# A change to a kernel

A Trainium2 kernel in raw Bass. Each change is traced through the code before it is run; then its result is given, and at the end why.

## The reference

~~~python
import numpy as np
import jax
import jax.numpy as jnp
def _softmax(x, axis=-1):
    return jax.nn.softmax(x, axis=axis)
def _gelu(x):
    return jax.nn.gelu(x, approximate=True)
def _silu(x):
    return jax.nn.silu(x)
def _sigmoid(x):
    return jax.nn.sigmoid(x)
def _layernorm(x, axis=-1, eps=1e-05):
    m = jnp.mean(x, axis=axis, keepdims=True)
    v = jnp.var(x, axis=axis, keepdims=True)
    return (x - m) / jnp.sqrt(v + eps)
def _scatter_add(tgt, idx, src, axis=0):
    return tgt.at[idx].add(src)
def _segment_sum(src, seg, n):
    return jax.ops.segment_sum(src, seg, n)
kernel_name = 'mk_adj_resnorm_d1_adj_r2_2c1de7'
def setup_inputs(seed: int=0):
    np.random.seed(seed)
    _w = jnp.asarray
    def _rec_inputs():
        import jax
        import jax.numpy as jnp
        _gk = jax.random.key(seed)
        x = -0.000929 + 1 * jax.random.normal(jax.random.fold_in(_gk, 1), (8192, 128), jnp.float32)
        _a = jax.random.bernoulli(jax.random.fold_in(_gk, 2), 0.000244141, (8192, 8192))
        _a = jnp.logical_or(_a, jnp.eye(8192, dtype=bool))
        _af = _a.astype(jnp.float32)
        _af = _af * jax.random.uniform(jax.random.fold_in(_gk, 3), (8192, 8192), jnp.float32, 0.05, 1)
        adj = _af
        return (x, adj)
    x, adj = _rec_inputs()
    def _L0_gnn_setup():
        import jax, jax.numpy as jnp
        import numpy as np
        N = 4096
        F_IN = 128
        F_OUT = 128
        key = jax.random.key(seed)
        k1, k2, k3, k4 = jax.random.split(key, 4)
        x = jax.random.normal(k1, (N, F_IN), dtype=jnp.float32)
        adjacency = jax.random.uniform(k2, (N, N), dtype=jnp.float32)
        W = jax.random.normal(k3, (F_OUT, F_IN), dtype=jnp.float32) * (1.0 / np.sqrt(F_IN))
        b = jax.random.normal(k4, (F_OUT,), dtype=jnp.float32) * 0.01
        return {'x': x, 'adjacency': adjacency, 'W': W, 'b': b}
    _L0_gnn_all = _L0_gnn_setup()
    _L0_gnn_in = {k: v for k, v in _L0_gnn_all.items() if k in ('W', 'b')}
    del _L0_gnn_all
    return {'x': x, 'adj': adj, 'L0_gnn_W': _L0_gnn_in['W'], 'L0_gnn_b': _L0_gnn_in['b']}
def reference(x, adj, L0_gnn_W, L0_gnn_b):
    import jax
    import jax.numpy as jnp
    def _L0_gnn_ref(x, adjacency, W, b):
        import jax, jax.numpy as jnp
        import numpy as np
        N = 4096
        F_IN = 128
        F_OUT = 128
        a_hat = adjacency + jnp.eye(adjacency.shape[0], dtype=adjacency.dtype)
        dinv = jnp.sum(a_hat, axis=1) ** (-0.5)
        a_norm = dinv[:, None] * a_hat * dinv[None, :]
        support = x @ W.T + b
        return a_norm @ support
    x = _layernorm(x + _L0_gnn_ref(x, adj, L0_gnn_W, L0_gnn_b), axis=-1)
    return x
_drawn_inputs = setup_inputs
def setup_inputs(seed=0):
    import zlib
    import numpy as np
    out = dict(_drawn_inputs(seed))
    spreads = {}
    factors = {'L0_gnn_b': 6.437}
    for name, (base, spread) in spreads.items():
        noise = np.random.default_rng([zlib.crc32(name.encode()), seed]).standard_normal(out[name].shape)
        drawn = base * np.exp(spread * noise) if base else spread * noise
        out[name] = jnp.asarray(drawn.astype(out[name].dtype))
    for name, factor in factors.items():
        out[name] = (out[name] * factor).astype(out[name].dtype)
    return out
~~~

## The kernel

This version passes the check below. Lines that stand in the diff are not repeated here, as marked.

~~~python
from contextlib import ExitStack
# ... lines 2 to 7 stand in the diff
P = 128
T = 4
CH = T * P
U = 4
# ... lines 12 to 17 stand in the diff
    looped = trips if trips > 1 else 0
    return ([(first, looped)] if looped else []) + [(k, 0) for k in range(first + looped * U, end)]
def each(eng, spans, body):
    for base, trips in spans:
        if trips:
            with eng.Fori(0, trips) as q:
                for i in range(base, base + U):
                    body(i, q)
        else:
            body(base, 0)
def resnorm_gnn(nc, x, adj, W, b, out):
    N, F = x.shape
    G = N // CH
    assert F == P and tuple(adj.shape) == (N, N) and N % CH == 0 and G > 2 * U
    LAST = G - 1
    def unit_row(g):
        return g * g
    def unit_d(g):
        return g * g + g
    def unit_c(g):
        return g * g + g + 1
    def l_before(g):
        return g * (g - 1) // 2
    def summed_before(g):
        return g * (g + 1) // 2
    def r_count(g):
        return G - 1 - g
    def r_before(g):
        return sum(r_count(h) for h in range(g))
    x_g = x.rearrange("(g t p) f -> g p t f", p=P, t=T)
    out_g = out.rearrange("(g t p) f -> g p t f", p=P, t=T)
    def group(ap, g):
        return ap[g] if isinstance(g, int) else ap[bass.ds(g, 1)].rearrange("a p t f -> (a p) t f")
# ... lines 51 to 58 stand in the diff
            return ctx.enter_context(nc.psum_tensor(name, [P, n, CH], F32))
        ring = sb("ring", [P, RING, T, CH])
# ... lines 61 to 69 stand in the diff
        dinv = sb("dinv", [P, G, T])
        neg_half = sb("neg_half", [P, T])
        ident = sb("ident", [P, P])
        w_rows = sb("w_rows", [P, F])
        w_t = sb("w_t", [P, F])
        ones = sb("ones", [1, P])
        bias = sb("bias", [1, F])
        x_rows = sb("x_rows", [P, 2, T, F])
        x_t = sb("x_t", [P, 2, CH])
# ... lines 79 to 85 stand in the diff
        half_var = sb("half_var", [P, T])
        var_eps = sb("var_eps", [P, T])
        neg_mean = sb("neg_mean", [P, T])
        rstd = sb("rstd", [P, FIN, T])
        shift = sb("shift", [P, FIN, T])
        y_out = sb("y_out", [P, 2, T, F])
        ps_t = bank("ps_t", T)
        ps_row = bank("ps_row", 1)
        ps_col = bank("ps_col", 2)
        ps_fin = bank("ps_fin", 1)
        const_in = sem("const_in")
        x_in = [sem(f"x_in{k}") for k in range(2)]
        ring_in = [sem(f"ring_in{k}") for k in range(RING)]
        r_in = [sem(f"r_in{k}") for k in range(RRING)]
        res_in = [sem(f"res_in{k}") for k in range(FIN)]
        stored = [sem(f"stored{k}") for k in range(2)]
        zeroed = sem("zeroed")
        const_set = sem("const_set")
        wt_done = sem("wt_done")
        wt_copied = sem("wt_copied")
        xt_done = sem("xt_done")
        xt_copied = sem("xt_copied")
# ... lines 108 to 129 stand in the diff
        def ring_at(s0, i):
            return (s0 + i) % RING
        def ring_landed(eng, s0, i, q):
            eng.wait_ge(ring_in[ring_at(s0, i)], (q + ((s0 + i) // RING + 1)) * 16)
        def r_landed(eng, n0, i, q):
            eng.wait_ge(r_in[(n0 + i) % RRING], (q + ((n0 + i) // RRING + 1)) * 16)
        @block.sync
# ... lines 137 to 143 stand in the diff
                sp.dma_start(ring[:, slot], chunk(g, c)).then_inc(ring_in[slot], 16)
            def load_ld(g):
                def body(i, q):
                    n = summed_before(g) + (i - RING + 1 if i >= RING else 0)
                    need = q * U + n if i >= RING else n
                    load_ring(g, q * U + i, unit_row(g), i, q, need)
                return body
            def load_c(g):
                def body(i, q):
                    load_ring(q * U + i, g, unit_c(g), i, q, summed_before(g) + min(max(g + 2 + i - RING, 0), g + 1))
                return body
            def load_r(g):
# ... lines 156 to 162 stand in the diff
            sp.dma_start(w_rows[:], W).then_inc(const_in, 16)
            sp.dma_start(bias[:], b.rearrange("(a f) -> a f", a=1)).then_inc(const_in, 16)
            load_ld(0)(0, 0)
            each(sp, [(k, 0) for k in range(RRING)] + runs(RRING, r_count(0)), load_r(0))
            for g in range(G):
                if g > 0:
                    each(sp, [(k, 0) for k in range(1, min(g, RING))] + runs(RING, g), load_ld(g))
                    load_ld(g)(g, 0)
                both = min(g, r_count(g + 1)) if g < LAST else 0
                peeled = min(g, RING)
                each(sp, [(k, 0) for k in range(min(both, RING))] + runs(RING, both),
                     lambda i, q: (load_c(g)(i, q), load_r(g + 1)(i, q)))
                each(sp, [(k, 0) for k in range(both, peeled)] + runs(max(both, peeled), g), load_c(g))
                if g < LAST:
                    load_ld(g + 1)(0, 0)
                    each(sp, runs(both, r_count(g + 1)), load_r(g + 1))
        @block.gpsimd
        def _(pool):
            nc.gpsimd.memset(ident[:], 0.0).then_inc(zeroed, 1)
            nc.gpsimd.memset(ones[:], 1.0).then_inc(const_set, 1)
            nc.gpsimd.memset(neg_half[:], -0.5).then_inc(const_set, 1)
            pool.wait_ge(zeroed, 1)
            nc.gpsimd.affine_select(out=ident[:], in_=ident[:], compare_op=ALU.not_equal, fill=1.0, base=0,
# ... lines 186 to 207 stand in the diff
                    pool.wait_ge(normed, e - FIN + 1)
                if e >= 1:
                    pool.wait_ge(scale_ready, e)
                nc.gpsimd.tensor_scalar(neg_mean[:], halves[:, slot, 0], -0.5, None, ALU.mult).then_inc(pool_step, 1)
                nc.gpsimd.tensor_scalar(half_var[:], halves[:, slot, 2], 1.0 / F, EPS, ALU.mult, ALU.add)\
                  .then_inc(pool_step, 1)
                nc.gpsimd.tensor_tensor(diff_sq[:], halves[:, slot, 1], halves[:, slot, 1], ALU.mult)\
                  .then_inc(pool_step, 1)
                pool.wait_ge(pool_step, 6 * e + 3)
                nc.gpsimd.tensor_scalar(diff_var[:], diff_sq[:], 0.25, None, ALU.mult).then_inc(pool_step, 1)
                pool.wait_ge(pool_step, 6 * e + 4)
                nc.gpsimd.tensor_tensor(var_eps[:], diff_var[:], half_var[:], ALU.add).then_inc(pool_step, 1)
                pool.wait_ge(pool_step, 6 * e + 5)
# ... lines 221 to 226 stand in the diff
                act.dma_start(x_rows[:, slot], group(x_g, q * U + i)).then_inc(x_in[slot], 16)
            load_x(0, 0, 0)
            load_x(1, 0, 1)
            act.wait_ge(wt_done, 1)
            nc.scalar.copy(w_t[:], ps_fin[:, 0, 0:F]).then_inc(wt_copied, 1)
            def copy_support(i, q, more):
                slot = i % 2
                act.wait_ge(xt_done, q * U + i + 1)
                if i >= 2:
                    act.wait_ge(sup_done, q * U + (i - 1))
                nc.scalar.copy(x_t[:, slot], ps_t[:, slot]).then_inc(xt_copied, 1)
                if more:
                    load_x(i + 2, q, slot)
                act.wait_ge(sup_done, q * U + i + 1)
                nc.scalar.copy(support[:, bass.ds(q * U + i, 1)].rearrange("p a t f -> p (a t f)"),
                               ps_t[:, 2 + slot]).then_inc(sup_copied, 1)
# ... lines 243 to 268 stand in the diff
                slot = i % FIN
                act.dma_start(x_res[:, slot], group(x_g, fin_row(i, q))).then_inc(res_in[slot], 16)
            def norm(i, q, more):
                slot = i % FIN
                act.wait_ge(scale_ready, q * U + i + 1)
                if i >= 2:
                    act.wait_ge(stored[i % 2], (q * (U // 2) + (i - 2) // 2 + 1) * 16)
                for t in range(T):
                    done = nc.scalar.activation(y_out[:, i % 2, t], z[:, slot, t], ACT.Identity,
                                                bias=shift[:, slot, t:t + 1], scale=rstd[:, slot, t:t + 1])
                done.then_inc(normed, 1)
                if more:
                    load_res(i + FIN, q)
                act.wait_ge(normed, q * U + i + 1)
                act.dma_start(group(out_g, fin_row(i, q)), y_out[:, i % 2]).then_inc(stored[i % 2], 16)
# ... lines 284 to 318 stand in the diff
                    dve.wait_ge(mm_done, (q * U + (unit_c(g) + i + 1)) * T)
                    rows = y_acc[:, bass.ds(q * U + i, 1)].rearrange("p a c -> p (a c)")
                    to = rows if g < LAST else y_last[:, (i + 1) % 2]
# ... lines 322 to 391 stand in the diff
            pe.wait_ge(const_set, 3)
            nc.tensor.transpose(ps_fin[:, 0, 0:F], w_rows[:], ident[:]).then_inc(wt_done, 1)
            def turn_x(i, q):
                slot = i % 2
                pe.wait_ge(x_in[slot], (q * (U // 2) + (i // 2 + 1)) * 16)
                if i >= 2:
                    pe.wait_ge(xt_copied, q * U + (i - 1))
                for t in range(T):
                    done = nc.tensor.transpose(ps_t[:, slot, t * P:(t + 1) * P], x_rows[:, slot, t], ident[:])
                done.then_inc(xt_done, 1)
            def mul_x(i, q):
                slot = i % 2
                pe.wait_ge(xt_copied, q * U + i + 1)
                if i >= 2:
                    pe.wait_ge(sup_copied, q * U + (i - 1))
                for t in range(T):
                    to = ps_t[:, 2 + slot, t * F:(t + 1) * F]
                    nc.tensor.matmul(to, x_t[:, slot, t * P:(t + 1) * P], w_t[:], start=True, stop=False)
                    done = nc.tensor.matmul(to, ones[:], bias[:], start=False, stop=True)
                done.then_inc(sup_done, 1)
            turn_x(0, 0)
            pe.wait_ge(wt_copied, 1)
            each(pe, [(0, 0)] + [(k, 0) for k in range(1, 3)] + runs(3, G - 1),
                 lambda i, q: (turn_x(i + 1, q), mul_x(i, q)))
            mul_x(G - 1, 0)
            pe.wait_ge(sup_copied, G)
            def turn(s0, i, q, j):
                if j == 0:
                    ring_landed(pe, s0, i, q)
                slot = ring_at(s0, i)
                for t in range(T):
# ... lines 423 to 464 stand in the diff
                e = q * U + i
                if i == 0:
# ... lines 467 to 473 stand in the diff
                done.then_inc(y_turned, 1)
            each(pe, [(0, 0)] + runs(1, LAST - 1), lambda i, q: (unit_of_c(LAST)(i, q), turn_back(i, q)))
            unit_of_c(LAST, False)(LAST - 1, 0)
            turn_back(LAST - 1, 0)
            turn_back(LAST, 0)
_INS = ['x', 'adj', 'L0_gnn_W', 'L0_gnn_b']
def kernel(**inputs):
    import numpy as _np
    import concourse.bacc as _bacc
    from concourse import mybir as _mybir
    from concourse.bass_utils import run_bass_kernel_spmd as _run
    nc = _bacc.Bacc("TRN2", target_bir_lowering=False, num_devices=1)
    arrays, args = {}, []
    for name in _INS:
        a = _np.ascontiguousarray(inputs[name])
        arrays[f"in_{name}_dram"] = a
        args.append(nc.dram_tensor(f"in_{name}_dram", a.shape, _mybir.dt.from_np(a.dtype), kind="ExternalInput").ap())
    x = arrays["in_x_dram"]
    args.append(nc.dram_tensor("out_0_dram", x.shape, _mybir.dt.from_np(x.dtype), kind="ExternalOutput").ap())
    resnorm_gnn(nc, *args)
    r = _run(nc, [arrays], core_ids=[0])
    return r.results[0]["out_0_dram"]
~~~

## The check

Each version is built for the chip and then run in the instruction-level simulator with its race detector on. The run must end, and the outputs must be finite and agree with the reference within bounds. A version can fail by a data race, a semaphore race, a deadlock, NaN or inf, wrong values, a read of memory that it has not written, or a refusal by the build. The simulator fills memory that was never written with NaN and refuses most reads of bytes that still belong to an earlier tile.

## Change 1, to the kernel above

~~~diff
--- before.py
+++ after.py
@@ -2,6 +2,8 @@
 import concourse.bass as bass
 from concourse import mybir
 F32 = mybir.dt.float32
+F32R = mybir.dt.float32r
+BF16 = mybir.dt.bfloat16
 ALU = mybir.AluOpType
 ACT = mybir.ActivationFunctionType
 AX_X = mybir.AxisListType.X
@@ -12,6 +14,7 @@
 RING = U
 RRING = U
 FIN = 4
+V = 1
 EPS = 1e-5
 def runs(first, end):
     trips = max(end - first, 0) // U
@@ -51,8 +54,8 @@
     def chunk(g, c):
         return adj[bass.ds(g * CH, CH), bass.ds(c * CH, CH)].rearrange("(t p) c -> p t c", p=P)
     with ExitStack() as ctx:
-        def sb(name, shape):
-            return ctx.enter_context(nc.sbuf_tensor(name, shape, F32))
+        def sb(name, shape, dtype=F32):
+            return ctx.enter_context(nc.sbuf_tensor(name, shape, dtype))
         def sem(name):
             return ctx.enter_context(nc.semaphore(name))
         def bank(name, n):
@@ -61,9 +64,13 @@
         r_ring = sb("r_ring", [P, RRING, T, CH])
         support = sb("support", [P, G, T, F])
         y_acc = sb("y_acc", [P, G, CH])
-        a_t = sb("a_t", [P, T, CH])
-        l_stage = sb("l_stage", [P, 2, T, F])
-        d_stage = sb("d_stage", [P, 2, T, F])
+        a_hi = sb("a_hi", [P, T, CH], F32R)
+        a_lo = sb("a_lo", [P, T, CH], F32R)
+        l_hi = sb("l_hi", [P, 2, T, F], F32R)
+        l_lo = sb("l_lo", [P, 2, T, F], F32R)
+        d_hi = sb("d_hi", [P, 2, T, F], F32R)
+        d_lo = sb("d_lo", [P, 2, T, F], F32R)
+        unused = sb("unused", [P, T - V, CH], BF16)
         part = sb("part", [P, 2, T, G])
         row_sum = sb("row_sum", [P, 2, T])
         deg = sb("deg", [P, G, T])
@@ -79,7 +86,7 @@
         y_last = sb("y_last", [P, 2, CH])
         x_res = sb("x_res", [P, FIN, T, F])
         z = sb("z", [P, FIN, T, F])
-        stats = sb("stats", [P, T, 6])
+        stats = sb("stats", [P, 2, T, 6])
         halves = sb("halves", [P, FIN, 3, T])
         diff_sq = sb("diff_sq", [P, T])
         diff_var = sb("diff_var", [P, T])
@@ -108,22 +115,30 @@
         sup_done = sem("sup_done")
         sup_copied = sem("sup_copied")
         trans_done = sem("trans_done")
-        evac_done = sem("evac_done")
+        hi_done = sem("hi_done")
+        lo_done = sem("lo_done")
         mm_done = sem("mm_done")
-        ld_summed = sem("ld_summed")
-        r_summed = sem("r_summed")
+        ld_sum_v = sem("ld_sum_v")
+        ld_sum_a = sem("ld_sum_a")
+        r_sum_v = sem("r_sum_v")
+        r_sum_a = sem("r_sum_a")
         row_summed = sem("row_summed")
         deg_ready = sem("deg_ready")
         dinv_ready = sem("dinv_ready")
         ds_ready = sem("ds_ready")
-        ds_saved = sem("ds_saved")
-        l_staged = sem("l_staged")
+        d_hi_ready = sem("d_hi_ready")
+        d_lo_ready = sem("d_lo_ready")
+        l_hi_ready = sem("l_hi_ready")
+        l_lo_ready = sem("l_lo_ready")
         row_saved = sem("row_saved")
         col_added = sem("col_added")
         y_turned = sem("y_turned")
-        fin_step = sem("fin_step")
+        y_read = sem("y_read")
+        pool_step = sem("pool_step")
+        z_scaled = sem("z_scaled")
+        z_ready = sem("z_ready")
+        stats_step = sem("stats_step")
         stats_ready = sem("stats_ready")
-        pool_step = sem("pool_step")
         scale_ready = sem("scale_ready")
         normed = sem("normed")
         block = ctx.enter_context(nc.Block())
@@ -137,7 +152,8 @@
         def _(sp):
             def load_ring(g, c, s0, i, q, summed):
                 if not isinstance(summed, int) or summed > 0:
-                    sp.wait_ge(ld_summed, summed)
+                    sp.wait_ge(ld_sum_v, summed)
+                    sp.wait_ge(ld_sum_a, summed)
                 if s0 + i >= RING:
                     sp.wait_ge(trans_done, (q * U + (s0 + i - RING + 1)) * T)
                 slot = ring_at(s0, i)
@@ -156,7 +172,8 @@
                 def body(i, q):
                     n0 = r_before(g)
                     if n0 + i >= RRING:
-                        sp.wait_ge(r_summed, q * U + (n0 + i - RRING + 1))
+                        sp.wait_ge(r_sum_v, q * U + (n0 + i - RRING + 1))
+                        sp.wait_ge(r_sum_a, q * U + (n0 + i - RRING + 1))
                     slot = (n0 + i) % RRING
                     sp.dma_start(r_ring[:, slot], chunk(g, q * U + (i + g + 1))).then_inc(r_in[slot], 16)
                 return body
@@ -186,22 +203,30 @@
                                     pattern=[[-1, P]], channel_multiplier=1).then_inc(const_set, 1)
             pool.wait_ge(const_set, 3)
             for g in range(G):
-                def stage(i, q):
-                    if i < 2:
-                        if g > 1:
-                            pool.wait_ge(mm_done, unit_d(g - 1) * T)
-                        pool.wait_ge(ds_saved, g)
-                    else:
-                        pool.wait_ge(mm_done, (q * U + (unit_row(g) + i - 1)) * T)
-                    nc.gpsimd.tensor_copy(l_stage[:, (l_before(g) + i) % 2],
-                                          support[:, bass.ds(q * U + i, 1)].rearrange("p a t f -> p (a t) f"))\
-                      .then_inc(l_staged, 1)
-                each(pool, [(k, 0) for k in range(min(g, 2))] + runs(2, g), stage)
+                def stage_lo(i, q):
+                    slot = (l_before(g) + i) % 2
+                    pool.wait_ge(l_hi_ready, q * U + (l_before(g) + i + 1))
+                    nc.gpsimd.tensor_tensor(l_lo[:, slot],
+                                            support[:, bass.ds(q * U + i, 1)].rearrange("p a t f -> p (a t) f"),
+                                            l_hi[:, slot].bitcast(F32), ALU.subtract).then_inc(l_lo_ready, 1)
+                each(pool, runs(0, g), stage_lo)
                 pool.wait_ge(deg_ready, g + 1)
                 nc.gpsimd.tensor_tensor(dinv[:, g], deg[:, g], neg_half[:], ALU.pow).then_inc(dinv_ready, 1)
-                pool.wait_ge(ds_ready, g + 1)
-                nc.gpsimd.tensor_copy(support[:, g], d_stage[:, g % 2]).then_inc(ds_saved, 1)
-            for e in range(G):
+                pool.wait_ge(dinv_ready, g + 1)
+                if g == 0:
+                    pool.wait_ge(sup_copied, G)
+                nc.gpsimd.tensor_tensor(support[:, g], support[:, g],
+                                        dinv[:, g].unsqueeze(2).to_broadcast([P, T, F]), ALU.mult)\
+                  .then_inc(ds_ready, 1)
+            def add_x(e):
+                row, slot = (e - 1) % G, e % FIN
+                pool.wait_ge(y_read, e + 1)
+                nc.gpsimd.tensor_tensor(z[:, slot], z[:, slot], dinv[:, row].unsqueeze(2).to_broadcast([P, T, F]),
+                                        ALU.mult).then_inc(z_scaled, 1)
+                pool.wait_ge(z_scaled, e + 1)
+                pool.wait_ge(res_in[slot], (e // FIN + 1) * 16)
+                nc.gpsimd.tensor_tensor(z[:, slot], z[:, slot], x_res[:, slot], ALU.add).then_inc(z_ready, 1)
+            def scale(e):
                 slot = e % FIN
                 pool.wait_ge(stats_ready, e + 1)
                 if e >= FIN:
@@ -221,6 +246,11 @@
                 nc.gpsimd.tensor_tensor(rstd[:, slot], var_eps[:], neg_half[:], ALU.pow).then_inc(pool_step, 1)
                 pool.wait_ge(pool_step, 6 * e + 6)
                 nc.gpsimd.tensor_tensor(shift[:, slot], neg_mean[:], rstd[:, slot], ALU.mult).then_inc(scale_ready, 1)
+            for e in range(G):
+                add_x(e)
+                if e >= 1:
+                    scale(e - 1)
+            scale(G - 1)
         @block.scalar
         def _(act):
             def load_x(i, q, slot):
@@ -243,26 +273,82 @@
             each(act, [(0, 0), (1, 0)] + runs(2, G - 2), lambda i, q: copy_support(i, q, True))
             copy_support(G - 2, 0, False)
             copy_support(G - 1, 0, False)
+            def part_at(g, c, t):
+                return part[:, g % 2, t, bass.ds(c, 1)]
+            def sum_share(chunk_in, g, c, summed, before, q):
+                if not isinstance(before, int) or before > 0:
+                    act.wait_ge(summed, before)
+                for t in range(V, T):
+                    done = nc.scalar.activation(unused[:, t - V], chunk_in[:, t], ACT.Copy,
+                                                accum_out=part_at(g, c, t))
+                done.then_inc(summed, 1)
+            def sum_ld(g, i, q):
+                ring_landed(act, unit_row(g), i, q)
+                other = r_before(g + 1)
+                if other:
+                    act.wait_ge(r_sum_a, other)
+                sum_share(ring[:, ring_at(unit_row(g), i)], g, q * U + i, ld_sum_a, q * U + (summed_before(g) + i), q)
+            def sum_r(g):
+                def body(i, q):
+                    n0 = r_before(g)
+                    r_landed(act, n0, i, q)
+                    if g > 0:
+                        act.wait_ge(ld_sum_a, summed_before(g))
+                    sum_share(r_ring[:, (n0 + i) % RRING], g, q * U + (i + g + 1), r_sum_a, q * U + (n0 + i), q)
+                return body
+            def stage_hi(g, i, q):
+                if i + l_before(g) >= 2:
+                    last = (unit_row(g) + i - 1) if i >= 2 else unit_d(g - 1)
+                    act.wait_ge(mm_done, (q * U + last) * T)
+                if i == 0:
+                    act.wait_ge(ds_ready, g)
+                nc.scalar.copy(l_hi[:, (l_before(g) + i) % 2],
+                               support[:, bass.ds(q * U + i, 1)].rearrange("p a t f -> p (a t) f"))\
+                  .then_inc(l_hi_ready, 1)
             def evac(s0, i, q, j):
                 act.wait_ge(trans_done, (q * U + (s0 + i)) * T + (j + 1))
                 if s0 + i >= 1:
                     act.wait_ge(mm_done, (q * U + (s0 + i - 1)) * T + (j + 1))
-                nc.scalar.copy(a_t[:, j], ps_t[:, j]).then_inc(evac_done, 1)
-            def unit(s0, i, q, more=True):
+                nc.scalar.copy(a_hi[:, j], ps_t[:, j]).then_inc(hi_done, 1)
+            def unit(s0, i, q, more=True, between=None):
                 evac(s0, i, q, 2)
                 evac(s0, i, q, 3)
+                if between:
+                    between()
                 if more:
                     evac(s0, i + 1, q, 0)
                     evac(s0, i + 1, q, 1)
+            def unit_l(g):
+                def body(i, q):
+                    sum_ld(g, i + 1, q)
+                    unit(unit_row(g), i, q, True, lambda: stage_hi(g, i + 1, q))
+                return body
+            def split_ds(g):
+                act.wait_ge(ds_ready, g + 1)
+                if g >= 2:
+                    act.wait_ge(mm_done, unit_row(g - 1) * T)
+                nc.scalar.copy(d_hi[:, g % 2], support[:, g]).then_inc(d_hi_ready, 1)
+            each(act, runs(0, r_count(0)), sum_r(0))
             evac(0, 0, 0, 0)
             evac(0, 0, 0, 1)
             for g in range(G):
-                each(act, runs(0, g), lambda i, q: unit(unit_row(g), i, q))
+                if g == 0:
+                    sum_ld(0, 0, 0)
+                else:
+                    sum_ld(g, 0, 0)
+                    stage_hi(g, 0, 0)
+                    each(act, runs(0, g - 1), unit_l(g))
+                    sum_ld(g, g, 0)
+                    unit(unit_row(g), g - 1, 0)
+                split_ds(g)
                 unit(unit_d(g), 0, 0)
                 act.wait_ge(mm_done, (unit_d(g) + 1) * T)
                 nc.scalar.copy(y_acc[:, g] if g < LAST else y_last[:, 0], ps_row[:, 0]).then_inc(row_saved, 1)
                 if g < LAST:
-                    each(act, runs(0, g), lambda i, q: unit(unit_c(g), i, q))
+                    both = min(g, r_count(g + 1))
+                    each(act, runs(0, both), lambda i, q: (unit(unit_c(g), i, q), sum_r(g + 1)(i, q)))
+                    each(act, runs(both, g), lambda i, q: unit(unit_c(g), i, q))
+                    each(act, runs(both, r_count(g + 1)), sum_r(g + 1))
             def fin_row(i, q):
                 return LAST if (isinstance(q, int) and i == 0) else q * U + (i - 1)
             def load_res(i, q):
@@ -284,35 +370,64 @@
             for e in range(FIN):
                 load_res(e, 0)
             s0 = unit_c(LAST)
-            for k in range(4):
+            LAG = 3
+            for k in range(LAG + 2):
                 unit(s0, k, 0)
-                if k >= 2:
-                    norm(k - 2, 0, True)
-            each(act, runs(4, LAST - 3),
-                 lambda i, q: (unit(s0, i, q), norm(i - 2, q, True)))
-            for k in range(LAST - 3, LAST):
+                if k >= LAG:
+                    norm(k - LAG, 0, True)
+            tail = G - FIN + LAG
+            each(act, runs(LAG + 2, tail),
+                 lambda i, q: (unit(s0, i, q), norm(i - LAG, q, True)))
+            for k in range(tail, LAST):
                 unit(s0, k, 0, k < LAST - 1)
-                norm(k - 2, 0, k - 2 + FIN < G)
-            for e in range(LAST - 2, G):
-                norm(e, 0, False)
+                norm(k - LAG, 0, False)
+            for e in range(max(LAST, tail) - LAG, G):
+                norm(e, 0, e + FIN < G)
             act.wait_ge(stored[0], G // 2 * 16)
             act.wait_ge(stored[1], G // 2 * 16)
         @block.vector
         def _(dve):
-            def sum_ld(g):
-                def body(i, q):
-                    ring_landed(dve, unit_row(g), i, q)
-                    nc.vector.tensor_reduce(part[:, g % 2, :, bass.ds(q * U + i, 1)].rearrange("p t a -> p (t a)"),
-                                            ring[:, ring_at(unit_row(g), i)], AX_X, ALU.add).then_inc(ld_summed, 1)
-                return body
+            def sum_ld(g, i, q):
+                ring_landed(dve, unit_row(g), i, q)
+                nc.vector.tensor_reduce(part[:, g % 2, 0:V, bass.ds(q * U + i, 1)].rearrange("p t a -> p (t a)"),
+                                        ring[:, ring_at(unit_row(g), i), 0:V], AX_X, ALU.add).then_inc(ld_sum_v, 1)
             def sum_r(g):
                 def body(i, q):
                     n0 = r_before(g)
                     r_landed(dve, n0, i, q)
                     nc.vector.tensor_reduce(
-                        part[:, g % 2, :, bass.ds(q * U + (i + g + 1), 1)].rearrange("p t a -> p (t a)"),
-                        r_ring[:, (n0 + i) % RRING], AX_X, ALU.add).then_inc(r_summed, 1)
-                return body
+                        part[:, g % 2, 0:V, bass.ds(q * U + (i + g + 1), 1)].rearrange("p t a -> p (t a)"),
+                        r_ring[:, (n0 + i) % RRING, 0:V], AX_X, ALU.add).then_inc(r_sum_v, 1)
+                return body
+            def lo(s0, i, q, j):
+                dve.wait_ge(hi_done, (q * U + (s0 + i)) * T + (j + 1))
+                nc.vector.tensor_tensor(a_lo[:, j], ps_t[:, j], a_hi[:, j].bitcast(F32), ALU.subtract)\
+                  .then_inc(lo_done, 1)
+            def unit(s0, i, q, more=True, between=None):
+                lo(s0, i, q, 2)
+                lo(s0, i, q, 3)
+                if between:
+                    between()
+                if more:
+                    lo(s0, i + 1, q, 0)
+                    lo(s0, i + 1, q, 1)
+            def unit_l(g):
+                def body(i, q):
+                    sum_ld(g, i + 1, q)
+                    unit(unit_row(g), i, q)
+                return body
+            def total(g):
+                dve.wait_ge(ld_sum_v, summed_before(g + 1))
+                dve.wait_ge(ld_sum_a, summed_before(g + 1))
+                dve.wait_ge(r_sum_v, r_before(g + 1))
+                dve.wait_ge(r_sum_a, r_before(g + 1))
+                nc.vector.tensor_reduce(row_sum[:, g % 2], part[:, g % 2], AX_X, ALU.add).then_inc(row_summed, 1)
+                dve.wait_ge(row_summed, g + 1)
+                nc.vector.tensor_scalar(deg[:, g], row_sum[:, g % 2], 1.0, None, ALU.add).then_inc(deg_ready, 1)
+            def split_ds(g):
+                dve.wait_ge(d_hi_ready, g + 1)
+                nc.vector.tensor_tensor(d_lo[:, g % 2], support[:, g], d_hi[:, g % 2].bitcast(F32), ALU.subtract)\
+                  .then_inc(d_lo_ready, 1)
             def add_c(g):
                 def body(i, q):
                     n = l_before(g) + i
@@ -322,70 +437,63 @@
                     nc.vector.tensor_tensor(to, rows, ps_col[:, n % 2], ALU.add).then_inc(col_added, 1)
                 return body
             each(dve, runs(0, r_count(0)), sum_r(0))
+            lo(0, 0, 0, 0)
+            lo(0, 0, 0, 1)
             for g in range(G):
-                each(dve, runs(0, g), sum_ld(g))
-                sum_ld(g)(g, 0)
-                dve.wait_ge(ld_summed, summed_before(g + 1))
-                dve.wait_ge(r_summed, r_before(g + 1))
-                nc.vector.tensor_reduce(row_sum[:, g % 2], part[:, g % 2], AX_X, ALU.add).then_inc(row_summed, 1)
-                dve.wait_ge(row_summed, g + 1)
-                nc.vector.tensor_scalar(deg[:, g], row_sum[:, g % 2], 1.0, None, ALU.add).then_inc(deg_ready, 1)
-                dve.wait_ge(sup_copied, G)
-                if g >= 2:
-                    dve.wait_ge(mm_done, unit_row(g - 1) * T)
-                    dve.wait_ge(ds_saved, g - 1)
-                dve.wait_ge(dinv_ready, g + 1)
-                nc.vector.tensor_tensor(d_stage[:, g % 2], support[:, g],
-                                        dinv[:, g].unsqueeze(2).to_broadcast([P, T, F]), ALU.mult)\
-                  .then_inc(ds_ready, 1)
+                sum_ld(g, 0, 0)
+                if g == 0:
+                    total(g)
+                else:
+                    each(dve, runs(0, g - 1), unit_l(g))
+                    sum_ld(g, g, 0)
+                    unit(unit_row(g), g - 1, 0, True, lambda: total(g))
+                split_ds(g)
+                unit(unit_d(g), 0, 0)
+                if g > 0:
+                    dve.wait_ge(row_saved, g)
+                    dve.wait_ge(col_added, l_before(g))
                 if g < LAST:
-                    if g > 0:
-                        dve.wait_ge(row_saved, g)
-                        dve.wait_ge(col_added, l_before(g))
                     both = min(g, r_count(g + 1))
-                    each(dve, runs(0, both), lambda i, q: (add_c(g)(i, q), sum_r(g + 1)(i, q)))
-                    each(dve, runs(both, g), add_c(g))
+                    each(dve, runs(0, both),
+                         lambda i, q: (unit(unit_c(g), i, q), add_c(g)(i, q), sum_r(g + 1)(i, q)))
+                    each(dve, runs(both, g), lambda i, q: (unit(unit_c(g), i, q), add_c(g)(i, q)))
                     each(dve, runs(both, r_count(g + 1)), sum_r(g + 1))
-            def finish(i, q):
+            def read_y(i, q):
                 slot = i % FIN
                 row = LAST if (isinstance(q, int) and i == 0) else q * U + (i - 1)
                 e = q * U + i
                 if i >= FIN:
                     dve.wait_ge(normed, e - (FIN - 1))
                 dve.wait_ge(y_turned, e + 1)
-                if isinstance(row, int):
-                    ds, d = support[:, row], dinv[:, row]
-                else:
-                    ds = support[:, bass.ds(row, 1)].rearrange("p a t f -> p (a t) f")
-                    d = dinv[:, bass.ds(row, 1)].rearrange("p a t -> p (a t)")
+                ds = support[:, bass.ds(row, 1)].rearrange("p a t f -> p (a t) f")
                 turned = ps_fin[:, 0].rearrange("p (t f) -> p t f", f=F)
-                nc.vector.tensor_tensor(z[:, slot], turned, ds, ALU.add).then_inc(fin_step, 1)
-                dve.wait_ge(fin_step, e * 4 + 1)
-                nc.vector.tensor_tensor(z[:, slot], z[:, slot], d.unsqueeze(2).to_broadcast([P, T, F]), ALU.mult)\
-                  .then_inc(fin_step, 1)
-                dve.wait_ge(fin_step, e * 4 + 2)
-                dve.wait_ge(res_in[slot], (q + i // FIN + 1) * 16)
-                nc.vector.tensor_tensor(z[:, slot], z[:, slot], x_res[:, slot], ALU.add).then_inc(fin_step, 1)
-                dve.wait_ge(fin_step, e * 4 + 3)
+                nc.vector.tensor_tensor(z[:, slot], turned, ds, ALU.add).then_inc(y_read, 1)
+            def halve(i, q):
+                slot = i % FIN
+                e = q * U + i
+                dve.wait_ge(z_ready, e + 1)
                 for t in range(T):
-                    done = nc.vector.bn_stats(stats[:, t], z[:, slot, t])
-                done.then_inc(fin_step, 1)
-                dve.wait_ge(fin_step, e * 4 + 4)
-                mean_e, mean_o = stats[:, :, 1], stats[:, :, 4]
+                    done = nc.vector.bn_stats(stats[:, i % 2, t], z[:, slot, t])
+                done.then_inc(stats_step, 1)
+                dve.wait_ge(stats_step, e + 1)
+                mean_e, mean_o = stats[:, i % 2, :, 1], stats[:, i % 2, :, 4]
                 nc.vector.tensor_tensor(halves[:, slot, 0], mean_e, mean_o, ALU.add)
                 nc.vector.tensor_tensor(halves[:, slot, 1], mean_e, mean_o, ALU.subtract)
-                nc.vector.tensor_tensor(halves[:, slot, 2], stats[:, :, 2], stats[:, :, 5], ALU.add)\
+                nc.vector.tensor_tensor(halves[:, slot, 2], stats[:, i % 2, :, 2], stats[:, i % 2, :, 5], ALU.add)\
                   .then_inc(stats_ready, 1)
-            dve.wait_ge(row_saved, LAST)
-            dve.wait_ge(ds_saved, G)
-            dve.wait_ge(col_added, l_before(LAST))
-            def last(i, q):
+            def last(i, q, more=True):
                 if i >= 2:
                     dve.wait_ge(y_turned, q * U + i)
+                unit(unit_c(LAST), i, q, more)
                 add_c(LAST)(i, q)
-                finish(i, q)
-            each(dve, [(k, 0) for k in range(4)] + runs(4, LAST), last)
-            finish(LAST, 0)
+                if i >= 1:
+                    halve(i - 1, q)
+                read_y(i, q)
+            each(dve, [(k, 0) for k in range(5)] + runs(5, LAST - 1), last)
+            last(LAST - 1, 0, False)
+            halve(LAST - 1, 0)
+            read_y(LAST, 0)
+            halve(LAST, 0)
         @block.tensor
         def _(pe):
             pe.wait_ge(const_in, 32)
@@ -423,42 +531,44 @@
                     done = nc.tensor.transpose(ps_t[:, j, t * P:(t + 1) * P],
                                                ring[:, slot, t, j * P:(j + 1) * P], ident[:])
                 done.then_inc(trans_done, 1)
-            def mul(s0, i, q, j, weights, to, start, stop):
-                pe.wait_ge(evac_done, (q * U + (s0 + i)) * T + (j + 1))
-                nc.tensor.matmul(to, weights[:, j], a_t[:, j], start=start, stop=stop).then_inc(mm_done, 1)
-            def unit(s0, i, q, weights, to, opens, closes, more=True):
+            def mul(s0, i, q, j, w_hi, w_lo, to, start, stop):
+                pe.wait_ge(lo_done, (q * U + (s0 + i)) * T + (j + 1))
+                nc.tensor.matmul(to, w_hi[:, j], a_hi[:, j], start=start, stop=False)
+                nc.tensor.matmul(to, w_hi[:, j], a_lo[:, j], start=False, stop=False)
+                nc.tensor.matmul(to, w_lo[:, j], a_hi[:, j], start=False, stop=stop).then_inc(mm_done, 1)
+            def unit(s0, i, q, w_hi, w_lo, to, opens, closes, more=True):
                 turn(s0, i, q, 2)
-                mul(s0, i, q, 0, weights, to, opens, False)
+                mul(s0, i, q, 0, w_hi, w_lo, to, opens, False)
                 turn(s0, i, q, 3)
-                mul(s0, i, q, 1, weights, to, False, False)
+                mul(s0, i, q, 1, w_hi, w_lo, to, False, False)
                 if more:
                     turn(s0, i + 1, q, 0)
-                mul(s0, i, q, 2, weights, to, False, False)
+                mul(s0, i, q, 2, w_hi, w_lo, to, False, False)
                 if more:
                     turn(s0, i + 1, q, 1)
-                mul(s0, i, q, 3, weights, to, False, closes)
+                mul(s0, i, q, 3, w_hi, w_lo, to, False, closes)
             def unit_of_l(g):
                 def body(i, q):
                     n = l_before(g) + i
-                    pe.wait_ge(l_staged, q * U + (n + 1))
+                    pe.wait_ge(l_lo_ready, q * U + (n + 1))
                     if i == 0:
                         pe.wait_ge(row_saved, g)
-                    unit(unit_row(g), i, q, l_stage[:, n % 2], ps_row[:, 0], i == 0, False)
+                    unit(unit_row(g), i, q, l_hi[:, n % 2], l_lo[:, n % 2], ps_row[:, 0], i == 0, False)
                 return body
             def unit_of_c(g, more=True):
                 def body(i, q):
                     n = l_before(g) + i
                     if n >= 2:
                         pe.wait_ge(col_added, q * U + (n - 1))
-                    unit(unit_c(g), i, q, d_stage[:, g % 2], ps_col[:, n % 2], True, True, more)
+                    unit(unit_c(g), i, q, d_hi[:, g % 2], d_lo[:, g % 2], ps_col[:, n % 2], True, True, more)
                 return body
             turn(0, 0, 0, 0)
             turn(0, 0, 0, 1)
             for g in range(G):
                 if g > 0:
                     each(pe, [(0, 0)] + runs(1, g), unit_of_l(g))
-                pe.wait_ge(ds_ready, g + 1)
-                unit(unit_d(g), 0, 0, d_stage[:, g % 2], ps_row[:, 0], g == 0, True)
+                pe.wait_ge(d_lo_ready, g + 1)
+                unit(unit_d(g), 0, 0, d_hi[:, g % 2], d_lo[:, g % 2], ps_row[:, 0], g == 0, True)
                 if g < LAST:
                     each(pe, runs(0, g), unit_of_c(g))
             def turn_back(i, q):
@@ -467,7 +577,7 @@
                     pe.wait_ge(row_saved, G)
                 else:
                     pe.wait_ge(col_added, e + l_before(LAST))
-                    pe.wait_ge(fin_step, e * 4 - 3)
+                    pe.wait_ge(y_read, e)
                 for t in range(T):
                     done = nc.tensor.transpose(ps_fin[:, 0, t * P:(t + 1) * P],
                                                y_last[:, i % 2, t * P:(t + 1) * P], ident[:])
~~~

### Trace

1. The hunks, in the diff's order.
   - Dtypes F32R and BF16 are added, along with `V = 1`.
   - `sb` takes a dtype. `a_t`, `l_stage` and `d_stage` become hi/lo pairs, `unused` is new, and `stats` gets two slots.
   - Semaphores: `evac_done` becomes `hi_done`/`lo_done`, the sums split into `_v` and `_a`, and `y_read`, `z_scaled`, `z_ready`, `stats_step` and others appear.
   - SP waits on both halves of each sum.
   - Pool makes `l_lo`, scales `support[:, g]` in place, and runs `add_x` and `scale` in the finish.
   - ACT sums rows `V..T-1`, writes `l_hi`, `d_hi` and `a_hi`, and its final loop uses `LAG = 3` and `tail`.
   - DVE sums row 0, writes `a_lo` and `d_lo`, and splits the finish into `read_y` and `halve`.
   - PE issues three matmuls per j and waits on `lo_done`, `l_lo_ready` and `d_lo_ready`.

2. Sizes. N = 8192 and CH = 512, so G = 16, LAST = 15, U = RING = FIN = 4. The four large tensors (`ring`, `r_ring`, `support`, `y_acc`) take 32 KiB each, 128 in all. `a_hi` and `a_lo` take 16, the l and d pairs 16, `unused` 3, and `x_res` and `z` 16. `x_rows`, `x_t`, `y_last` and `y_out` take 16, and the small tensors a few KiB. The total is near 200 KiB, under the roughly 208 KiB the Trainium skill gives as usable. PSUM stays at 4+1+2+1 = 8 banks.

3. Can PE overwrite a `ps_t` bank that DVE still reads? `lo` waits on `hi_done`, reads bank j, and increments `lo_done`. PE issues `turn(s0, i + 1, q, 0)` only after `mul(s0, i, q, 0, ...)`, whose first line waits on `lo_done` for that bank. The other three j follow the same order. `a_hi` is rewritten only after `mm_done` for the previous unit's j, and `a_lo` inherits that through `hi_done`. No overlap remains.

4. Is `l_hi` reused too early? In `stage_hi`, index 1 inside a `Fori` body with q = 1 waits for only `unit_d(g - 1) + 4` units, while real index 5 needs `g*g + 4`. That wait alone is weak. The call, however, runs as `between`, after `evac(s0, i, q, 3)`. With s0 + i = g² + 4 that evac waits for `(g² + 3)*4 + 4` = 4(g² + 4). The slot is free by that wait.

5. `d_hi` slot g%2: `split_ds` waits for `unit_row(g - 1) * T`, which ends the last C unit of g-2. `d_lo` follows `d_hi_ready`. `support[:, g]` is rewritten by Pool after `dinv_ready`, with `sup_copied` at g = 0; `stage_hi(g, 0, 0)` waits on `ds_ready` before earlier rows are read.

6. Sums: `part` and `unused` are written by ACT after waiting for its preceding share (`act.wait_ge(summed, before)`) and for the other family (`r_sum_a` or `ld_sum_a`). `total` waits on all four counters. SP reloads a ring slot only after both halves plus `trans_done`. Every element of `part[:, g % 2]` has a writer: row 0 from DVE, rows 1 to 3 from ACT.

7. Does `total(g)` placed inside DVE's unit stall? It needs ACT's `sum_ld(g, g, 0)`, which ACT issues before `unit(unit_row(g), g - 1, 0)`. DVE has already issued `lo` 2 and 3, so PE can go on. That cycle does not form.

8. Finish buffers. `read_y` waits on `normed >= e - 3` before rewriting `z[:, slot]`. `turn_back` waits on `y_read` before reusing `ps_fin`. Two `stats` slots suffice: `z_ready` e+1 comes after Pool's `scale(e - 2)`, which waited on `stats_ready` e-1. `y_last` slot 0 is rewritten in `last(1)` after `read_y(0)` waited for `y_turned` 1.

9. Does ACT's lag of 3 match the pipeline? `scale(e)` follows `add_x(e + 1)`, which needs `read_y(e + 1)` in DVE's `last(e + 1)`. That trip needs hi parts through unit e+2, banks 0 and 1, issued in ACT's `unit(s0, e + 1, 0)`. ACT calls `norm(k - 3)` after `unit` k, so the first and middle trips proceed.

10. The last trips of ACT's loop. `tail = G - FIN + LAG` = 16 - 4 + 3 = 15. `runs(LAG + 2, tail)` is `runs(5, 15)`: trips = 10 // 4 = 2, giving `[(5, 2), (13, 0), (14, 0)]`. The lambda calls `unit(s0, i, q)` with the default `more=True`, also at i = 14. The loop holding `unit(s0, k, 0, k < LAST - 1)` is `range(15, 15)`, which is empty.

11. What does `unit(s0, 14, 0)` wait for? s0 = `unit_c(15)` = 225 + 16 = 241. After evacs 2 and 3 of unit 255 it calls `evac(s0, 15, 0, 0)`, whose first line waits for `trans_done >= (241 + 15)*4 + 1` = 1025.

12. Can `trans_done` reach 1025? Only `turn` increments it. PE's units are numbered 0 to 255, four turns each, for a total of 1024. PE's last unit is `unit_of_c(LAST, False)(LAST - 1, 0)`, so no turn of unit 256 follows. `turn_back` increments `y_turned` instead. DVE likewise ends with `last(LAST - 1, 0, False)`. The removed code ended its loop at LAST - 3 and passed `k < LAST - 1` for the remaining units, so it had no such wait.

13. Consequence: ACT stops there before `norm(11, 0, True)`. `normed` stays at 11, so DVE's final `read_y(LAST, 0)` waits for `normed >= 12` and stops as well. The last row groups are never stored.

14. Operands: each matmul has F32R on both sides with an fp32 PSUM output. The DVE subtract takes one PSUM input and one SBUF input. Pool touches no PSUM, and `accum_out` goes to fp32. The Trainium skill does not say how the builder checks F32R producers, but every writer of those tiles writes under the F32R dtype.

15. Weighing: the examined reuse and ordering questions close. The wait for 1025 against a maximum of 1024 is certain on every schedule. The forecast is a hang on ACT near the end of the run, with no earlier race found.

Verdict before the run: it deadlocks (chance of passing: 3 in 100).

### Result

The version deadlocked.

~~~text
DeadlockException: Deadlock detected!
simulate(): machine quiescent with 6 timeline(s) still parked — deadlock:
  The program has branches, so an instruction said to be still to come may never run.
  Core 0: ACT is stuck at I-8896 (EventSemaphore, just before kernel.py:312): trans_done (Sem125) is 1024 and must be >= 1025. Everything found on this core that adds to it has run; PE I-19654 (Matmult, kernel.py:531) is the last in program order.
  Core 0: PE is stuck at I-19687 (EventSemaphore, just after kernel.py:582): barrier_Pool_Activation_PE_DVE_SP_release (Sem97) is 0 and must be >= 1. PL I-19694 (EventSemaphore) would add 4, but comes 22 instructions after I-2831, where PL is stuck.
  Core 0: DVE is stuck at I-12645 (EventSemaphore, just before kernel.py:470): normed (Sem151) is 11 and must be >= 12. ACT I-8906 (Activation, kernel.py:363) would add 1, but comes 8 instructions after I-8896, where ACT is stuck; 4 more instructions would add to it.
  Core 0: SP is stuck at I-19691 (EventSemaphore, just after kernel.py:160): barrier_Pool_Activation_PE_DVE_SP_release (Sem97) is 0 and must be >= 1. PL I-19694 (EventSemaphore) would add 4, but comes 22 instructions after I-2831, where PL is stuck.
  Core 0: PL is stuck at I-2831 (TensorTensor, kernel.py:224): y_read (Sem144) is 15 and must be >= 16. DVE I-12646 (TensorTensor, kernel.py:470) would add 1, but comes 1 instruction after I-12645, where DVE is stuck.
~~~

## Trying a fix

Steps 10 to 12 hold: ACT's stuck wait for `trans_done` 1025 against 1024 is the surplus evacuation in unit 14, set off by `tail` reaching 15. The repair must peel unit 14 with `more=False` while `norm(11)` still issues `load_res(15)`.

~~~diff
--- before.py
+++ after.py
@@ -376,10 +376,10 @@
                 if k >= LAG:
                     norm(k - LAG, 0, True)
-            tail = G - FIN + LAG
+            tail = min(G - FIN + LAG, LAST - 1)
             each(act, runs(LAG + 2, tail),
                  lambda i, q: (unit(s0, i, q), norm(i - LAG, q, True)))
             for k in range(tail, LAST):
                 unit(s0, k, 0, k < LAST - 1)
-                norm(k - LAG, 0, False)
+                norm(k - LAG, 0, k - LAG + FIN < G)
             for e in range(max(LAST, tail) - LAG, G):
                 norm(e, 0, e + FIN < G)
~~~

With `tail` 14 the loop covers units 5 to 13, and the peeled unit 14 asks for no transpose beyond 1024. `norm(11)` raises `normed` to 12, which frees `read_y(15)`, and its `load_res(15)` keeps the residual counts right. Norms 12 to 15 load nothing more. No tensor or semaphore is added. The remaining risk is a wrong value or a race in the last row groups, which the hang kept from running; that risk looks small. Chance of passing: 90 in 100.

The patched version passed the check.

The run confirms that the program now ends and agrees with the reference in the simulator; it was not run on a chip. The patch cures the fault: it takes away only the surplus look-ahead, adds no wait and gives up no part of the change. The two changed lines were tested together, so neither is proven alone. The second restores `load_res(15)`, which the lowered `tail` would otherwise have dropped.

## Why change 1 failed

The deciding rule comes from the code: a wait must not exceed the sum of all increments that can reach its semaphore. A chip would hang too, since no instruction adds the missing one. What protected these lines before the change was a peeled last trip with its own look-ahead flag; with FIN - LAG = 1 the new `tail` equals LAST for any G, so the flag's guard sits in an empty loop.

The trace in hindsight. The forecast was right. Steps 10 to 12 decided it, and they hold on a recount; step 13 gives the consequence for `normed` correctly. Step 14 is too wide: only the three matmuls in `mul` have F32R on both sides, while `mul_x` multiplies F32 tiles, and the DVE subtract in `split_ds` takes two SBUF inputs. Neither bears on the hang.

The runs settle that the build accepted the F32R operands that step 14 left open, and that the memory total of step 2 fits. They also show that none of the earlier waits stopped the run before unit 14. The patched version keeps the hi/lo staging and the sum sharing of steps 3 to 8 unchanged, which supports those closings in the simulator.

To carry over. When a software-pipelined loop's end bound is rewritten from other constants, compute its last trip with the real sizes and check that the trip which must not look ahead still gets the flag. Compare the highest wait value with the total of all increments.
